# A change to a kernel

A Trainium2 kernel in Tile for eight cores. Each change is traced through the code before it is run; then its result is given, and at the end why.

## The inputs

From the reference program:

~~~python
kernel_name = 'mk_seq_postln_d2_jaxref_r8_db498f'
~~~

The reference program's inputs, by name, type and shape, before any split over the cores:

~~~text
L0_attn_x: bfloat16 [1, 1024, 256]
L0_attn_Wqkv: bfloat16 [256, 768]
L0_attn_bqkv: bfloat16 [768]
L0_attn_Wo: bfloat16 [256, 256]
L0_attn_bo: bfloat16 [256]
L0_ffn_w_gate: bfloat16 [256, 1024]
L0_ffn_w_up: bfloat16 [256, 1024]
L0_ffn_w_down: bfloat16 [1024, 256]
L1_attn_in_proj_w: bfloat16 [1024, 256]
L1_attn_conv_w: bfloat16 [512, 4]
L1_attn_conv_b: bfloat16 [512]
L1_attn_x_proj_w: bfloat16 [48, 512]
L1_attn_dt_proj_w: bfloat16 [512, 16]
L1_attn_dt_proj_b: bfloat16 [512]
L1_attn_A_log: bfloat16 [512, 16]
L1_attn_D: bfloat16 [512]
L1_attn_out_proj_w: bfloat16 [256, 512]
L1_ffn_gate_w: bfloat16 [16, 256]
L1_ffn_w_gate_up: bfloat16 [16, 256, 352]
L1_ffn_w_down: bfloat16 [16, 176, 256]
L1_ffn_shared_gate_up: bfloat16 [256, 704]
L1_ffn_shared_down: bfloat16 [352, 256]
~~~

## The kernel

This version passes the check below. Parts that the changes do not touch are left out, as marked.

~~~python
import numpy as np
import concourse.bass as bass
from concourse import mybir
AF = mybir.ActivationFunctionType
ALU = mybir.AluOpType
BF = mybir.dt.bfloat16
F16 = mybir.dt.float16
F32 = mybir.dt.float32
I32 = mybir.dt.int32
GROUPS = [list(range(8))]
EPS = 1e-5
MASK = -1e30
STEPS = [[0], [1], [2], [3], [4, 5], [6, 7]]
def input_shard_spec():
    return {"L1_attn_A_log": (("core_a", "core_b", "hbm"), None)}
def _tables():
    import ml_dtypes
    bf = ml_dtypes.bfloat16
    p = np.arange(128)
    mk = np.zeros((8, 128, 128), np.float32)
    for r in range(8):
        k = np.maximum(0, -((-(p - r)) // 8))
        for q in range(4):
            mk[r, 32 * q + k, p] = 1.0
    mr = np.zeros((128, 2, 16), np.float32)
    for q in range(4):
        for k in range(17):
            mr[32 * q + k, :, :] = np.where(k > np.arange(16), MASK, 0.0)[None]
    mx = np.zeros((128, 240), np.float32)
    for q in range(4):
        for k in range(17):
            mx[32 * q + k] = np.where(k > np.arange(240) - 112, MASK, 0.0)
    ident = np.eye(128, dtype=np.float32)
    sel = np.zeros((128, 8, 8, 16), np.float32)
    for g in range(8):
        for j in range(8):
            sel[8 * g + j, g, j, :] = 1.0
            sel[64 + 8 * g + j, g, j, :] = 1.0
    selbc = np.zeros((128, 8, 16), np.float32)
    for base in (0, 32):
        for n in range(16):
            selbc[base + n, :, n] = 1.0
    sely = np.zeros((128, 4, 32), np.float32)
    for j in range(8):
        for n in range(16):
            for g in range(4):
                sely[16 * j + n, g, 8 * g + j] = 1.0
    hs = np.zeros((128, 8), np.float32)
    hs[np.arange(128), np.arange(128) // 16] = 1.0
    big = np.concatenate(
        [ident, mr.reshape(128, 32), hs, sel.reshape(128, 1024), selbc.reshape(128, 128), mx], axis=1
    )
    return mk.astype(bf), big.astype(bf), np.concatenate([ident, sely.reshape(128, 128)], 1).astype(np.float32)
def hi_view(ap2d):
    return ap2d.bitcast(BF).rearrange("p (n two) -> p n two", two=2)[:, :, 1]
def kernel(tc, ins, outs):
    nc = tc.nc
    V, S, G, T = nc.vector, nc.scalar, nc.gpsimd, nc.tensor
    out = outs[0]
    mk_np, big_np, idf_np = _tables()
    mk_d = nc.inline_tensor(mk_np, name="tab_mk")
    big_d = nc.inline_tensor(big_np, name="tab_big")
    idf_d = nc.inline_tensor(idf_np, name="tab_idf")
    pid = nc.sync.partition_id()
    with tc.sbuf_pool(name="w", bufs=1) as wp, tc.sbuf_pool(name="rot", bufs=3) as rp, tc.psum_pool(
        name="ps", bufs=5
    ) as pp:
        def ps(shape=(128, 512), dt=F32):
            return pp.tile(list(shape), dt, name="ps", tag="ps")
        def pacc(shape=(128, 4, 128), dt=F32):
            return pp.tile(list(shape), dt, name="pacc", tag="pacc", bufs=3)
        def sb(shape, dt, name):
            return wp.tile(list(shape), dt, name=name)
        order = tc.manual_schedule(engines={mybir.EngineType.PE})
        order.__enter__()
        acm = tc.sbuf_pool(name="attn", bufs=1)
        ap_ = acm.__enter__()
        def sa(shape, dt, name):
            return ap_.tile(list(shape), dt, name=name)
        ones = sb([128, 512], BF, "ones")
        V.memset(ones[:], 1.0)
        dma = nc.sync.dma_start
        x = ins["L0_attn_x"][0]
        xall = sa([128, 8, 256], BF, "xall")
        big = sb([128, 128 + 40 + 1024 + 128 + 240], BF, "big")
        wqkv = sa([128, 2, 768], BF, "wqkv")
        adma = nc.scalar.dma_start
        xown = sb([128, 256], BF, "xown")
        bkc = sb([128, 2], BF, "bkc")
        brow = sb([1, 768], BF, "brow")
        mk = sb([128, 128], BF, "mk")
        wqkv_d = ins["L0_attn_Wqkv"].rearrange("(k p) n -> p k n", p=128)
        for h in range(2):
            dma(out=xall[:, 2 * h : 2 * h + 2, :], in_=x[256 * h : 256 * h + 256].rearrange("(k p) c -> p k c", p=128))
        adma(out=big[:, 0:168], in_=big_d[:, 0:168])
        adma(out=wqkv[:, :, 0:256], in_=wqkv_d[:, :, 0:256])
        adma(out=wqkv[:, :, 256:512], in_=wqkv_d[:, :, 256:512])
        adma(out=brow[:], in_=ins["L0_attn_bqkv"].rearrange("(o n) -> o n", o=1))
        dma(out=xown[:], in_=x.rearrange("(i r) c -> r i c", r=8)[bass.ds(pid, 1)].rearrange("o i c -> (o i) c"))
        dma(out=xall[:, 4:8, :], in_=x[512:1024].rearrange("(k p) c -> p k c", p=128))
        dma(out=bkc[:], in_=ins["L0_attn_bqkv"][256:512].rearrange("(k p) -> p k", p=128))
        dma(out=mk[:], in_=mk_d[bass.ds(pid, 1)].rearrange("o p s -> (o p) s"))
        dma(out=wqkv[:, :, 512:768], in_=wqkv_d[:, :, 512:768])
        wg = sb([128, 2, 1024], BF, "wg")
        dma(out=wg[:], in_=ins["L0_ffn_w_gate"].rearrange("(k p) n -> p k n", p=128))
        wo = sa([128, 4, 256], BF, "wo")
        V.memset(wo[:], 0.0)
        bvq = sa([128, 4], BF, "bvq")
        V.memset(bvq[:], 0.0)
        bv_d = ins["L0_attn_bqkv"][512:768].rearrange("(c g e h) -> c e h g", c=2, g=4, e=2)
        for q in range(4):
            dma(out=bvq[32 * q : 32 * q + 16, :], in_=bv_d[q // 2, q % 2])
        wo_d = ins["L0_attn_Wo"].rearrange("(c g e h) m -> c e h g m", c=2, g=4, e=2)
        for c in range(2):
            for e in range(2):
                q = 2 * c + e
                for hl in range(2):
                    dma(out=wo[32 * q + 16 * hl : 32 * q + 16 * hl + 16, :, :], in_=wo_d[c, e])
        borow = sb([1, 256], BF, "borow")
        dma(out=borow[:], in_=ins["L0_attn_bo"].rearrange("(o n) -> o n", o=1))
        idf = sb([128, 256], F32, "idf")
        dma(out=idf[:], in_=idf_d[:, :])
        wu = sb([128, 2, 1024], BF, "wu")
        dma(out=wu[:], in_=ins["L0_ffn_w_up"].rearrange("(k p) n -> p k n", p=128))
        wd = sb([128, 2, 4, 256], BF, "wd")
        dma(out=wd[:], in_=ins["L0_ffn_w_down"].rearrange("(f p j) m -> p f j m", f=2, j=4))
        dma(out=big[:, 168:1560], in_=big_d[:, 168:1560])
        win = sb([128, 8, 256], BF, "win")
        for zz in range(2):
            for c in range(4):
                src = ins["L1_attn_in_proj_w"][512 * zz : 512 * zz + 512].rearrange(
                    "(s c a) k -> c s a k", c=4, a=16
                )
                dma(out=win[:, 4 * zz + c, :], in_=src[c])
        wout = sb([128, 2, 512], BF, "wout")
        dma(out=wout[:], in_=ins["L1_attn_out_proj_w"].rearrange("(k p) d -> p k d", p=128))
        xpw = sb([48, 512], BF, "xpw")
        dma(out=xpw[:], in_=ins["L1_attn_x_proj_w"][:, :])
        sgu = sb([128, 2, 704], BF, "sgu")
        dma(out=sgu[:], in_=ins["L1_ffn_shared_gate_up"].rearrange("(k p) n -> p k n", p=128))
        egu = sb([128, 2, 16, 352], BF, "egu")
        def load_egu(k):
            dma(out=egu[:, k], in_=ins["L1_ffn_w_gate_up"].rearrange("e (k p) n -> k p e n", p=128)[k])
        dtw = sb([128, 4, 16], BF, "dtw")
        for c in range(4):
            dma(out=dtw[:, c, :], in_=ins["L1_attn_dt_proj_w"].rearrange("(s c a) r -> c s a r", c=4, a=16)[c])
        load_egu(0)
        dtT = sb([81, 4, 128], BF, "dtT")
        for c in range(4):
            dma(
                out=dtT[80:81, c, :].rearrange("o (s a) -> o s a", a=16),
                in_=ins["L1_attn_dt_proj_b"].rearrange("(o s c a) -> c o s a", o=1, c=4, a=16)[c],
            )
        cwb = sb([128, 4, 4], BF, "cwb")
        cbb = sb([128, 2, 4], BF, "cbb")
        for c in range(4):
            dma(out=cwb[:, c, :], in_=ins["L1_attn_conv_w"].rearrange("(s c a) k -> c s a k", c=4, a=16)[c])
        load_egu(1)
        for c in range(4):
            dma(
                out=cbb[:, 0, c : c + 1],
                in_=ins["L1_attn_conv_b"].rearrange("(s c a o) -> c s a o", c=4, a=16, o=1)[c],
            )
            dma(out=cbb[:, 1, c : c + 1], in_=ins["L1_attn_D"].rearrange("(s c a o) -> c s a o", c=4, a=16, o=1)[c])
        alog = sb([128, 8], BF, "alog")
        dma(out=alog[:], in_=ins["L1_attn_A_log"].rearrange("(g j) n -> (j n) g", g=8))
        edn = sb([128, 22, 256], BF, "edn")
        dma(out=edn[:], in_=ins["L1_ffn_w_down"].rearrange("e i m -> (e i) m").rearrange("(k p) m -> p k m", p=128))
        gw = sb([16, 256], BF, "gw")
        dma(out=gw[:], in_=ins["L1_ffn_gate_w"][:, :])
        sdn = sb([128, 3, 256], BF, "sdn")
        dma(out=sdn[:, 0:2, :], in_=ins["L1_ffn_shared_down"][0:256].rearrange("(k p) n -> p k n", p=128))
        dma(out=sdn[0:96, 2, :], in_=ins["L1_ffn_shared_down"][256:352])
        ident = big[:, 0:128]
        mr = big[:, 128:160]
        hsel = big[:, 160:168]
        sel = big[:, 168:1192].rearrange("p (g m) -> p g m", g=8)
        selbc = big[:, 1192:1320]
        mxt = big[:, 1320:1560]
        identf = idf[:, 0:128]
        sely = idf[:, 128:256].rearrange("p (g m) -> p g m", g=4)
        ident16 = sb([128, 128], F16, "ident16")
        V.tensor_copy(ident16[:], ident)
        zeros = sb([1, 512], BF, "zeros")
        V.memset(zeros[:], 0.0)
        zq = sb([128, 32], BF, "zq")
        V.memset(zq[:], 0.0)
        warmact = sb([1, 1], F32, "warmact")
        mhalf = sb([128, 1], F32, "mhalf")
        G.memset(mhalf[:], -0.5)
        def layernorm(y, name):
            st = rp.tile([128, 6], F32, name=name + "st", tag="lnst")
            mv = rp.tile([128, 2], F32, name=name + "mv", tag="lnmv")
            ve = rp.tile([128, 1], F32, name=name + "ve", tag="lnve")
            rs = rp.tile([128, 1], F32, name=name + "rs", tag="lnrs")
            V.bn_stats(st[:], y)
            V.bn_aggr(mv[:], st[:])
            V.tensor_scalar(ve[:], mv[:, 1:2], EPS, None, ALU.add)
            G.tensor_tensor(rs[:], ve[:], mhalf[:], ALU.pow)
            return mv, rs
        def transpose_split(xn, dst_hi, dst_lo, pst):
            for k in range(2):
                T.transpose(pst[:, k, :], xn[:, 128 * k : 128 * k + 128], identf)
            S.copy(dst_hi, pst[:])
            V.tensor_tensor(dst_lo, pst[:], dst_hi, ALU.subtract)
        PE_ONLY = {mybir.EngineType.PE}
        xT = sa([128, 2, 1024], BF, "xT")
        xoT = sb([128, 2, 128], BF, "xoT")
        bkf = sb([128, 2], F32, "bkf")
        wq = sa([128, 2, 2, 256], BF, "wq")
        brq = sb([1, 2, 256], BF, "brq")
        qh = sa([128, 2, 2, 128], BF, "qh")
        ql = sa([128, 2, 2, 128], BF, "ql")
        kh = sa([128, 2, 1024], BF, "kh")
        kl = sa([128, 2, 1024], BF, "kl")
        vv = sa([128, 8, 16, 32], BF, "vv")
        def warm(n):
            p = ps()
            for _ in range(n):
                T.matmul(p[0:32, :], ones[:, 0:32], ones[:], start=True, stop=True)
        def keep(t_, start=False):
            for q in range(4):
                T.matmul(
                    t_[32 * q : 32 * q + 32, :], zq[:], ones[:], start=start, stop=True, skip_group_check=True
                )
        def xtrans(h):
            pt = (ps if h else pacc)((128, 2, 4, 128), BF)
            for b in range(4):
                for k in range(2):
                    T.transpose(pt[:, k, b, :], xall[:, 4 * h + b, 128 * k : 128 * k + 128], ident)
            for k in range(2):
                (V.tensor_copy if k + h == 0 else S.copy)(
                    xT[:, k, 512 * h : 512 * h + 512], pt[:, k].rearrange("p b s -> p (b s)")
                )
        def qtrans():
            pt = pacc((128, 2, 128), BF)
            for k in range(2):
                T.transpose(pt[:, k, :], xown[:, 128 * k : 128 * k + 128], ident)
            V.tensor_copy(xoT[:], pt[:])
        def qproj():
            pq = pacc((128, 2, 2, 128))
            for c in range(2):
                for e in range(2):
                    for k in range(2):
                        T.matmul(
                            pq[:, c, e, :], wq[:, k, e, 128 * c : 128 * c + 128], xoT[:, k, :], start=(k == 0), stop=False
                        )
                    T.matmul(
                        pq[:, c, e, :], brq[:, e, 128 * c : 128 * c + 128], ones[0:1, 0:128], start=False, stop=True
                    )
            S.copy(qh[:], pq[:])
            S.activation(qsq[:], qh[:].rearrange("p c e t -> p (c e t)"), AF.Square)
            V.tensor_tensor(ql[:], pq[:], qh[:], ALU.subtract)
        def kproj(c, h):
            p = ps()
            for k in range(2):
                T.matmul(
                    p[:],
                    wqkv[:, k, 256 + 128 * c : 384 + 128 * c],
                    xT[:, k, 512 * h : 512 * h + 512],
                    start=(k == 0),
                    stop=(k == 1),
                )
            hs = kh[:, c, 512 * h : 512 * h + 512]
            S.activation(hs, p[:], AF.Identity, bias=bkf[:, c : c + 1])
            V.scalar_tensor_tensor(
                kl[:, c, 512 * h : 512 * h + 512], p[:], bkf[:, c : c + 1], hs, ALU.add, ALU.subtract
            )
        def vproj(b2):
            p = ps((128, 2, 256))
            for b in range(2):
                kb = 2 * b2 + b
                for k in range(2):
                    T.matmul(
                        p[:, b, :], xT[:, k, 128 * kb : 128 * kb + 128], wqkv[:, k, 512:768], start=(k == 0), stop=(k == 1)
                    )
            dst = vv[:, 2 * b2 : 2 * b2 + 2]
            pv = p[:].rearrange("p b (h d) -> p b h d", d=16)
            S.copy(dst[:, :, :, 0:16], pv)
            V.tensor_tensor(dst[:, :, :, 16:32], pv, dst[:, :, :, 0:16], ALU.subtract)
        def scores(step, negm=None):
            banks = []
            for pair in ((0, 1), (2, 3)):
                banks += [ps(), ps()]
                off = 0
                for kb in step:
                    tt = 128 - 16 * kb
                    ks = slice(128 * kb, 128 * kb + 128)
                    qs = slice(16 * kb, 128)
                    def dst(g, c):
                        return banks[g][:, off + 2 * c * tt : off + 2 * (c + 1) * tt].rearrange("p (e t) -> p e t", e=2)
                    for c in range(2):
                        for n, (ka, qa) in enumerate(((kh, qh), (kl, qh), (kh, ql))):
                            for g in pair:
                                rows = slice(32 * g, 32 * g + 32)
                                first = n == 0 and off == 0 and c == 0
                                T.matmul(
                                    dst(g, c), ka[rows, c, ks], qa[rows, c, :, qs], start=first, stop=True,
                                    skip_group_check=not first,
                                )
                    for g in pair:
                        rows = slice(32 * g, 32 * g + 32)
                        T.matmul(
                            banks[g][:, off : off + 4 * tt].rearrange("p (q t) -> p q t", q=4)[:, :, 0:16],
                            mk[rows, :],
                            mr[rows, :].rearrange("p (o t) -> p o t", t=16)[:, 0:1, :].broadcast_to([32, 4, 16]),
                            start=False,
                            stop=True,
                            skip_group_check=True,
                        )
                    if negm is not None:
                        for c in range(2):
                            for g in pair:
                                T.matmul(
                                    dst(g, c),
                                    ones[32 * g : 32 * g + 2, 0:128],
                                    negm[32 * g : 32 * g + 2, 2 * c : 2 * c + 2, qs],
                                    start=False,
                                    stop=True,
                                    skip_group_check=True,
                                )
                    off += 4 * tt
            return banks
        def softnum(step, banks, n0, guard=None, between=None):
            pe = ap_.tile([128, 2048], F32, name="pe", tag="pe", bufs=3)
            pb = pe[:].bitcast(BF).rearrange("p (n two) -> p n two", two=2)
            for g in range(4):
                off = 0
                for kb in step:
                    tt = 128 - 16 * kb
                    def cut(t):
                        return t[:, 4 * off : 4 * off + 16 * tt].rearrange("p (q g t) -> p q g t", q=4, g=4)[:, :, g, :]
                    S.activation(
                        cut(pe[:]),
                        banks[g][:, off : off + 4 * tt].rearrange("p (q t) -> p q t", q=4),
                        AF.Exp,
                        scale=okk[:, kb : kb + 1] if guard is None else 1.0,
                    )
                    eng = G if (n0 + g) % 3 == 2 else V
                    eng.tensor_tensor(cut(pb[:, :, 0]), cut(pe[:]), cut(pb[:, :, 1]), ALU.subtract)
                    off += 4 * tt
                if between is not None:
                    between(g)
            return (pb,)
        def cuts(step, pb):
            off = 0
            for kb in step:
                tt = 128 - 16 * kb
                yield kb, pb[:, off : off + 16 * tt].rearrange("p (q g t) two -> p q g t two", q=4, g=4)
                off += 16 * tt
        def weighted(step, pb, po, pl):
            for kb, v in cuts(step, pb):
                for g in range(4):
                    for q in range(4):
                        T.matmul(
                            po[g // 2][32 * q : 32 * q + 32, g % 2, 16 * kb : 128, :],
                            vv[:, kb, 8 * (q // 2) + 2 * g + q % 2, :],
                            v[:, q, g],
                            start=(kb == 0 and g % 2 == 0),
                            stop=True,
                            skip_group_check=True,
                        )
            for kb, v in cuts(step, pb):
                for two in range(2):
                    for q in range(4):
                        T.matmul(
                            pl[32 * q : 32 * q + 32, 16 * kb : 128, :],
                            ones[:, 0:32],
                            v[:, q, :, :, two].rearrange("p g t -> p t g"),
                            start=(kb == 0 and two == 0),
                            stop=True,
                            skip_group_check=True,
                        )
        rec = rp.tile([128, 128, 4], F32, name="rec", tag="big", bufs=18)
        oT = rp.tile([128, 4, 128], F32, name="oT", tag="big", bufs=18)
        osum = rp.tile([128, 4, 128], F32, name="osum", tag="big", bufs=18)
        oTl = sb([128, 512], BF, "oTl")
        def acc_tiles():
            po = [pacc() for _ in range(2)]
            pl = pacc()
            return [
                t_[:].rearrange("p a x -> p (a x)").rearrange("p (g t two) -> p g t two", g=2, two=2) for t_ in po
            ], pl[:].rearrange("p a x -> p (a x)").rearrange("p (t g) -> p t g", g=4)
        def finish_cols(pl, kb):
            ts = slice(16 * kb, 16 * kb + 16)
            V.reciprocal(rec[:, ts], pl[:, ts])
        bkcol = bkc
        G.memset(wq[:], 0.0)
        G.memset(brq[:], 0.0)
        V.tensor_copy(bkf[:], bkcol[:])
        for e in range(2):
            for k in range(2):
                V.tensor_scalar(
                    wq[:, k, e, :].rearrange("p (h e d) -> p h e d", e=2, d=16)[:, :, e, :],
                    wqkv[:, k, 0:256].rearrange("p (h e d) -> p h e d", e=2, d=16)[:, :, e, :],
                    0.25,
                    None,
                    ALU.mult,
                )
# ... lines 400 to 417 left out
        def square_k(eng, k0, k1):
            ks = slice(128 * k0, 128 * k1)
            eng.tensor_tensor(ksq[:, :, ks], kh[:, :, ks], kh[:, :, ks], ALU.mult)
        def bound_q():
            p = ps((128, 2, 128))
            for e in range(2):
                T.matmul(
                    p[:], ones[:, 0:128], qsq[:].rearrange("p (c e t) -> p c e t", c=2, e=2)[:, :, e, :],
                    start=(e == 0), stop=(e == 1),
                )
            V.tensor_reduce(qmax[:], p[:], mybir.AxisListType.XY, ALU.max)
        def norm_k(k0, k1):
            p = ps()
            for kb in range(k0, k1):
                for c in range(2):
                    T.matmul(
                        p[:, 16 * kb + 8 * c : 16 * kb + 8 * c + 8], ksq[:, c, 128 * kb : 128 * kb + 128], hsel,
                        start=(kb == k0 and c == 0), stop=True, skip_group_check=True,
                    )
            V.tensor_reduce(
                kmax[:, k0:k1], p[:, 16 * k0 : 16 * k1].rearrange("p (k h) -> p k h", h=16), mybir.AxisListType.X, ALU.max
            )
        def check_k(k0, k1):
            V.tensor_scalar(okk[:, k0:k1], kmax[:, k0:k1], qmax[:], 5625.0, ALU.mult, ALU.is_le)
        def raise_flag():
            p = ps()
            T.matmul(p[0:1, 0:8], ones[:, 0:1], okb[:], start=True, stop=True)
            S.activation(cnt[:], p[0:1, 0:8], AF.Copy, accum_out=csum[:])
            G.tensor_scalar(flag[:], csum[:], 1023.5, None, ALU.is_lt)
        def late_check():
            norm_k(4, 8)
            check_k(4, 8)
            V.tensor_copy(okb[:], okk[:])
# ... lines 451 to 464 left out
        def early_check():
            norm_k(1, 4)
            check_k(1, 4)
        x1 = sb([128, 256], F32, "x1")
        x2 = sb([128, 256], F32, "x2")
        def attend(extra=None, negm=None):
# ... lines 471 to 504 left out
            for i in range(2):
                gs = slice(2 * i, 2 * i + 2)
                V.tensor_tensor(osum[:, gs], po[i][:, :, :, 1], osum[:, gs], ALU.add)
            for kb in pend[0]:
                finish_cols(pl, kb)
# ... lines 510 to 528 left out
            warm(5)
            mv, rs = layernorm(py[:], "ln1")
            V.tensor_scalar(x1[:], py[:], mv[:, 0:1], rs[:], ALU.subtract, ALU.mult)
        def row_max():
            mt = ap_.tile([128, 4, 128], BF, name="mt")
            negm = ap_.tile([128, 4, 128], BF, name="negm")
            V.memset(mt[:], 0.0)
            for c in range(2):
                for e in range(2):
                    for g in range(4):
                        rows = slice(32 * g, 32 * g + 32)
                        mm = rp.tile([128, 2], F32, name="mm", tag="mm", bufs=2)
# ... lines 541 to 590 left out
        def gate_up(f):
            pg = ps((128, 4, 128))
            pu = ps((128, 4, 128))
            for dstt, wv in ((pg, wgv), (pu, wuv)):
                for n, (hl, k) in enumerate(P4):
                    for j in range(4):
                        first = n == 0 and j == 0
                        T.matmul(
                            dstt[:, j, :], wv[:, k, f, j, :], x1T[:, hl, k, :], start=first, stop=True,
                            skip_group_check=not first,
                        )
            return pg, pu
        def sparse_act(f, pg, pu):
            sg = rp.tile([128, 4, 128], F32, name="sg", tag="big", bufs=18)
            h = rp.tile([128, 4, 128], F32, name="h", tag="big", bufs=18)
            kk = rp.tile([128, 4, 128], F32, name="kk", tag="big", bufs=18)
# ... lines 607 to 613 left out
            mx = rp.tile([128, 2, 128], F32, name="mx", tag="mx", bufs=2)
            mn = rp.tile([128, 2, 128], F32, name="mn", tag="mn", bufs=2)
            V.tensor_tensor(mx[:], kp[:, :, 0, :], kp[:, :, 1, :], ALU.max)
            V.tensor_tensor(mn[:], kp[:, :, 0, :], kp[:, :, 1, :], ALU.min)
            t1 = rp.tile([128, 128], F32, name="t1", tag="t1", bufs=2)
            t2 = rp.tile([128, 128], F32, name="t2", tag="t2", bufs=2)
# ... lines 620 to 622 left out
            msk = rp.tile([128, 4, 128], F32, name="msk", tag="big", bufs=18)
# ... lines 624 to 626 left out
            hm = rp.tile([128, 4, 128], F32, name="hm", tag="big", bufs=18)
            hl_ = rp.tile([128, 4, 128], BF, name="hl", tag="hl", bufs=2)
# ... lines 629 to 642 left out
        def prep_small():
            G.tensor_copy(cw[:], cwb[:])
            G.tensor_copy(cb[:], cbb[:])
        def prep_diag(eng, c):
            for k in range(4):
                eng.tensor_scalar(diag[:, c, k, :], ident, cw[:, c, k : k + 1], None, ALU.mult)
            eng.tensor_scalar(diag[:, c, 4, :], ident, cb[:, 0, c : c + 1], None, ALU.mult)
        def prep_win(k):
            pt = ps((128, 8, 128), BF)
            for b in range(8):
                T.transpose(pt[:, b, :], win[:, b, 128 * k : 128 * k + 128], ident)
            S.copy(winT[:, k], pt[:])
        def prep_xp():
            pt = pacc((128, 4, 48), BF)
            for c in range(4):
                T.transpose(pt[:, c, :], xpp[:, c].rearrange("e s a -> e (s a)"), ident[0:48, 0:48])
            for i in range(3):
                S.copy(xpT[:, :, 32 * i : 32 * i + 16], pt[:, :, 16 * ((i + 1) % 3) : 16 * ((i + 1) % 3) + 16])
            pt = pacc((16, 4, 128), BF)
            for c in range(4):
                T.transpose(pt[:, c, :], dtw[:, c, :], ident)
            S.copy(dtT[64:80], pt[:])
        def prep_out():
            pt = ps((128, 4, 256), BF)
            for c in range(4):
                for k in range(2):
                    T.transpose(pt[:, c, 128 * k : 128 * k + 128], wop[:, k, c].rearrange("p s a -> p (s a)"), ident)
            S.copy(woutT[:], pt[:])
            pt = ps((128, 2, 16), BF)
            for k in range(2):
                T.transpose(pt[:, k, :], gw[:, 128 * k : 128 * k + 128], ident[0:16, 0:16])
            S.activation(gwT[:], pt[:], AF.Copy, scale=0.5)
# ... lines 675 to 679 left out
        def ffn(main):
# ... lines 681 to 687 left out
            if main:
                S.activation(nega[:], alog[:], AF.Exp)
                V.tensor_scalar(nega[:], nega[:], -1.0, None, ALU.mult)
            S.activation(warmact[:], mhalf[0:1], AF.Silu)
            pgu = [gate_up(f) for f in range(2)]
            acts = [sparse_act(0, *pgu[0])]
# ... lines 694 to 722 left out
            aorder.__exit__(None, None, None)
            mv, rs = layernorm(py[:], "ln2")
            V.tensor_scalar(x2[:], py[:], mv[:, 0:1], rs[:], ALU.subtract, ALU.mult)
        prep_diag(G, 0)
        prep_diag(G, 1)
# ... lines 728 to 757 left out
        def sm_(shape, dt, name):
            return mp.tile(list(shape), dt, name=name)
# ... lines 760 to 785 left out
        def zproj(c):
            dst = pz[:, c, :].rearrange("p (i r) -> p i r", r=8)
            for n, (hl, k) in enumerate(P4):
                T.matmul(dst, winT[:, k, 4 + c, :], rv[:, hl, k, 1:17, :], start=(n == 0), stop=(n == 3))
# ... lines 790 to 813 left out
        S.activation(zs[:], pz[:], AF.Silu)
        S.activation(warmact[:], mhalf[0:1], AF.Softplus)
        xah = hi_view(xa[:].rearrange("p c t -> p (c t)"))
        px = ps((128, 128))
# ... lines 818 to 831 left out
        dts = rp.tile([128, 4, 128], F32, name="dts", tag="big", bufs=18)
# ... lines 833 to 837 left out
        us = rp.tile([128, 4, 128], F32, name="us", tag="big", bufs=18)
        def flat(t):
            return t.rearrange("p c t -> p (c t)")
# ... lines 841 to 843 left out
        S.copy(flat(usnd[:, 0]), hi_view(flat(us[:])))
        S.activation(warmact[:], mhalf[0:1], AF.Exp)
        V.tensor_tensor(flat(usnd[:, 1]), flat(us[:]), hi_view(flat(us[:])), ALU.subtract)
        dall = sm_([128, 8, 128], BF, "dall")
# ... lines 848 to 885 left out
        def bc_rep(h):
            for base, rep_ in ((0, brep), (32, crep)):
                p = ps()
                for hl in range(2):
                    T.matmul(
                        p[:].rearrange("p (r t) -> p r t", r=4),
                        selbc[base : base + 16, :],
                        bcall[base : base + 16, 4 * h : 4 * h + 4, hl, :],
                        start=(hl == 0),
                        stop=(hl == 1),
                    )
                S.copy(rep_[:, 512 * h : 512 * h + 512], p[:])
# ... lines 898 to 910 left out
        POOL_U = (4, 7, 10, 13)
        st = {}
        def bcast(n, rows):
            h, g = units[n]
            p = ps()
            T.matmul(p[:], sel[:, g, :], rows[:, 512 * h : 512 * h + 512], start=True, stop=True)
            return p
        def big(name):
            return rp.tile([128, 512], F32, name=name, tag="big", bufs=18)
        def do_spread(n):
            st[n, "p1"] = bcast(n, dfl)
            if n not in POOL_U:
                st[n, "p2"] = bcast(n, ufl)
        def do_pool_db(n):
            h, g = units[n]
            p = bcast(n, ufl)
            uc = big("uc")
            db = big("db")
            S.copy(uc[:], p[:])
            G.tensor_tensor(db[:], uc[:], brep[:, 512 * h : 512 * h + 512], ALU.mult)
            st[n, "db"] = db
        def do_exp(n):
            h, g = units[n]
            da = big("da")
            S.activation(da[:], st.pop((n, "p1"))[:], AF.Exp, scale=nega[:, g : g + 1])
            st[n, "da"] = da
        def do_db(n):
            h, g = units[n]
            if n not in POOL_U:
                db = big("db")
                V.tensor_tensor(db[:], st.pop((n, "p2"))[:], brep[:, 512 * h : 512 * h + 512], ALU.mult)
                st[n, "db"] = db
        def do_scan(n):
            h, g = units[n]
            hh = big("hs")
            V.tensor_tensor_scan(
                hh[:],
                st.pop((n, "da"))[:],
                st.pop((n, "db"))[:],
                0.0 if h == 0 else last[:, g : g + 1],
                ALU.mult,
                ALU.add,
            )
            prev[g] = hh
            if h == 0:
                S.copy(last[:, g : g + 1], hh[:, 511:512])
        def do_hc(n):
            h, g = units[n]
            hc = big("hc")
            cr = crep[:, 512 * h : 512 * h + 512]
            for cs in PIECES if n >= 13 else (slice(0, 512),):
                (V if n == 15 else G).tensor_tensor(hc[:, cs], prev[g][:, cs], cr[:, cs], ALU.mult)
            st[n, "hc"] = hc
        PIECES = (slice(0, 256), slice(256, 512))
        def collect(n, cs=slice(0, 512)):
            h, g = units[n]
            q = 2 * h + g // 4
            T.matmul(
                pyvf[32 * q : 32 * q + 32, cs],
                sely[:, g % 4, :],
                st[n, "hc"][:, cs],
                start=(g % 4 == 0),
                stop=(g % 4 == 3),
                skip_group_check=True,
            )
# ... lines 976 to 1023 left out
        S.copy(ysb[:, 512:1024], pyvf[64:128, :])
        S.activation(warmact[:], mhalf[0:1], AF.Silu)
        warm(9)
        yrc = sm_([128, 4, 128], F32, "yrc")
# ... lines 1028 to 1033 left out
        py = pyo
        yg = rp.tile([128, 512], F32, name="yg", tag="big", bufs=18)
# ... lines 1036 to 1046 left out
        warm(5)
        mv, rs = layernorm(py[:], "ln3")
        x3 = sb([128, 256], F32, "x3")
        V.tensor_scalar(x3[:], py[:], mv[:, 0:1], rs[:], ALU.subtract, ALU.mult)
        x3T = sb([128, 2, 2, 128], F16, "x3T")
        pt = ps((128, 2, 128))
# ... lines 1053 to 1069 left out
        py = pacc((128, 256))
        sgs = sb([128, 352], F32, "sgs")
        def shared():
            for k in range(2):
                T.matmul(pu[:, 0:352], x3T[:, 0, k, :], sgu[:, k, 352:704], start=(k == 0), stop=(k == 1))
            S.activation(sgs[:], pg[:, 0:352], AF.Silu)
        def shared_mult():
            V.tensor_tensor(hmo[:, 2816:3168], sgs[:], pu[:, 0:352], ALU.mult)
        shared()
        den = sb([128, 16], F32, "den")
        V.tensor_scalar(den[:], th[:], 1.0, None, ALU.add)
        V.reciprocal(den[:], den[:])
        shared_mult()
        ex = sb([128, 16], F32, "ex")
        sm = sb([128, 1], F32, "sm")
        V.scalar_tensor_tensor(ex[:], th[:], -1.0, den[:], ALU.add, ALU.mult, accum_out=sm[:])
        rsm = sb([128, 1], F32, "rsm")
        V.reciprocal(rsm[:], sm[:])
# ... lines 1088 to 1090 left out
        def expert(e):
            p = pacc((128, 512)) if e % 4 == 2 else ps()
            for k in range(2):
                T.matmul(p[:, 0:352], x3T[:, 0, k, :], egu[:, k, e, :], start=(k == 0), stop=(k == 1))
            se = rp.tile([128, 176], F32, name="se", tag="se", bufs=3)
            S.activation(se[:], p[:, 0:176], AF.Silu)
            V.scalar_tensor_tensor(
                hmo[:, 176 * e : 176 * e + 176], se[:], comb[:, e : e + 1], p[:, 176:352], ALU.mult, ALU.mult
            )
# ... lines 1100 to 1103 left out
        def turn(b):
            blk = batches[b]
            pt = ps((128, 8, 128), BF)
            hT = mp.tile([128, 8, 128], BF, name="hT", tag="hT", bufs=5)
# ... lines 1108 to 1119 left out
        def down(b):
            for i, (c0, w, wt) in enumerate(batches[b]):
                T.matmul(py[:], hTs[b][0:w, i, :], wt[0:w], start=False, stop=True, skip_group_check=True)
# ... lines 1123 to 1130 left out
        after = {
            3: [lambda: turn(0)],
            5: [lambda: down(0)],
            6: [lambda: turn(1)],
            8: [lambda: down(1)],
            11: [lambda: turn(2)],
# ... lines 1137 to 1144 left out
        torder.__exit__(None, None, None)
        mv, rs = layernorm(py[:], "ln4")
        x4 = sb([128, 256], BF, "x4")
        V.tensor_scalar(x4[:], py[:], mv[:, 0:1], rs[:], ALU.subtract, ALU.mult)
        fin = sm_([128, 8, 256], BF, "fin")
        with tc.collective(replica_groups=GROUPS, shared_outs=[fin[:]], sems=2) as cc:
# ... lines 1151 to 1165 left out
~~~

## The check

Each version is built for the chip and then run in the instruction-level simulator with its race detector on. The run must end, and the outputs must be finite and agree with the reference within bounds. A version can fail by a data race, a semaphore race, a deadlock, NaN or inf, wrong values, a read of memory that it has not written, or a refusal by the build. The simulator fills memory that was never written with NaN and refuses most reads of bytes that still belong to an earlier tile. Tile gives a tile its slot at its first write; tiles of one tag take their slots in the order in which the code first writes them, while other ready work may be reordered; a deadlock over slots is found when the kernel is built.

## Change 1, to the kernel above

~~~diff
--- before.py
+++ after.py
@@ -195,8 +195,7 @@
             rs = rp.tile([128, 1], F32, name=name + "rs", tag="lnrs")
             V.bn_stats(st[:], y)
             V.bn_aggr(mv[:], st[:])
-            V.tensor_scalar(ve[:], mv[:, 1:2], EPS, None, ALU.add)
-            G.tensor_tensor(rs[:], ve[:], mhalf[:], ALU.pow)
+            G.tensor_scalar(rs[:], mv[:, 1:2], EPS, -0.5, ALU.add, ALU.pow)
             return mv, rs
         def transpose_split(xn, dst_hi, dst_lo, pst):
             for k in range(2):
~~~

### Trace

1. There is one hunk, inside `layernorm`. It removes `V.tensor_scalar(ve[:], mv[:, 1:2], EPS, None, ALU.add)` and `G.tensor_tensor(rs[:], ve[:], mhalf[:], ALU.pow)`, and adds `G.tensor_scalar(rs[:], mv[:, 1:2], EPS, -0.5, ALU.add, ALU.pow)`. Touched buffers are `mv` [128,2], `rs` [128,1] and `ve` [128,1] under tags `lnmv`, `lnrs` and `lnve` of pool `rot` (bufs=3), with `mhalf` read less often. No PSUM bank is touched by the added line, and no semaphore is written by hand.

2. Arithmetic. Before: ve = var + 1e-5, then rs = ve ** mhalf, with `G.memset(mhalf[:], -0.5)`. After: op0 is add with EPS and op1 is pow with -0.5, so rs = (var + 1e-5) ** -0.5. Is the operand order reversed anywhere? The form is out, in, scalar1, scalar2, op0, op1. `V.tensor_scalar(x1[:], py[:], mv[:, 0:1], rs[:], ALU.subtract, ALU.mult)` shows the same order, with the tensor as the left operand, since (py - mean) * rs is the norm. The base is therefore the variance term and the exponent is -0.5. For var = 1 both versions give about 0.999995; for var = 0 both give about 316.2. Variance from `bn_aggr` is non-negative up to rounding, and the base is the same fp32 value as before, so no new NaN source appears.

3. Operand memory. `mv` and `rs` both come from `rp.tile(..., F32)`, and `rp` is `tc.sbuf_pool`, so the Pool engine reads and writes SBUF only. The PSUM source `py[:]` is still read by `V.bn_stats(st[:], y)` alone. The Trainium skill's PSUM page bars GpSimd from PSUM; the new line stays clear of that. The slice `mv[:, 1:2]` starts 4 bytes into a fp32 tile, which is element-aligned.

4. Is the instruction legal on Pool? `G.tensor_scalar(flag[:], csum[:], 1023.5, None, ALU.is_lt)` and `prep_diag(G, 0)`, which reaches `eng.tensor_scalar(...)`, establish the instruction on this engine with one op. The removed `G.tensor_tensor(..., ALU.pow)` establishes pow on this engine. The two-op form with immediates is seen on V but not on G in the printed lines. The Trainium skill does not say whether Pool takes add followed by pow in one tensor_scalar. No printed line refuses it, but this stays a residual build risk.

5. Who writes `mv[:, 1:2]` before G reads it? `V.bn_aggr(mv[:], st[:])` writes both columns. The new reader is on a different engine, so it needs a cross-engine wait. Formerly V to G went through `ve`; now it goes through `mv`. Both are tracked tiles, and Tile forms the RAW edge from the access history. No `tile_critical` surrounds the call. The cross-engine edge is thus built, not inherited from the removed line.

6. Slot reuse, calls ln1 to ln4. Calls 1, 2 and 3 first-write `lnmv` slots 0, 1 and 2; call 4 needs slot 0 again. The release of ln1's `mv` now waits for G's pow as well as V's x1 line. The x1 line itself reads `rs`, which G wrote, so it already follows the pow. By ln4 that is long past. `lnrs` keeps its order: G writes, V reads, and call 4 waits for x1. There is no cycle: V bn_aggr, G pow, V normalise.

7. `ve` is still created by `rp.tile` but is never written or read. Is that a read of unwritten bytes? The added line names `mv`, and no printed reader of `ve` remains, so NaN fill cannot reach an output. With slots given at first write, no `lnve` slot is ever claimed, so the tag cannot block.

8. `mhalf` keeps a reader: `S.activation(warmact[:], mhalf[0:1], AF.Silu)` and its siblings. Its memset still stands, and those reads remain ordered after it. Other `layernorm` callers shown use only the returned `mv, rs`, whose names and shapes are unchanged. Left-out lines cannot reach the local `ve`.

9. Neighbours. On Pool, the instruction reads and writes partition p only, so each core stays within its own 16 partitions; the skill's warning about one core reading another core's previous output does not apply. On V, `bn_aggr` is now followed by the normalise, which waits for G through `rs`.

10. Weighing. Values, ordering, slots and memory all close. The riskiest new access is Pool's read of `mv[:, 1:2]` straight after `V.bn_aggr(mv[:], st[:])`, closed by Tile's edge on that tile. The one open point is a build refusal of the two-op pow form on Pool, which nothing printed supports. The forecast is that the version should pass.

Verdict before the run: it passes the check (chance of passing: 66 in 100).

### Result

The version was refused by the build.

~~~text
AssertionError: tensor_scalar on nc.gpsimd: op0=add and op1=pow must each be one of bypass, add, subtract, mult, max, min, is_equal, is_gt, is_ge, is_le, is_lt, the Pool engine's TENSOR_SCALAR op set (neuron-cc: NCC_IXCG966 "Instruction engine check failed (Pool)"; a bit-vector op pair is a Vector-engine-only form there, NCC_IBIR766). not_equal and the bit-vector ops run on nc.vector.tensor_scalar; divide, pow, mod and abs_max on neither engine's tensor_scalar
~~~

## Trying a fix

The build refuses a `tensor_scalar` on `nc.gpsimd` with op0=add and op1=pow. Both must come from the Pool engine's listed set; add is in it, pow is not, and the message rules pow out of `nc.vector.tensor_scalar` too. The line is the added `G.tensor_scalar(rs[:], mv[:, 1:2], EPS, -0.5, ALU.add, ALU.pow)` in `layernorm`. Step 4 left this form open as a build risk; the pow it took from the removed line was established only for `tensor_tensor`. A repair can form (var + EPS) ** -0.5 with pow in `G.tensor_tensor`, the form that passed before. Moving the line to V would be refused as well. Adding EPS on Pool into `ve`, then raising it to `mhalf` there, keeps the change's aim: V stops at `bn_aggr`, and Pool reads `mv` directly.

~~~diff
--- before.py
+++ after.py
@@ -196,5 +196,6 @@
             V.bn_stats(st[:], y)
             V.bn_aggr(mv[:], st[:])
-            G.tensor_scalar(rs[:], mv[:, 1:2], EPS, -0.5, ALU.add, ALU.pow)
+            G.tensor_scalar(ve[:], mv[:, 1:2], EPS, None, ALU.add)
+            G.tensor_tensor(rs[:], ve[:], mhalf[:], ALU.pow)
             return mv, rs
         def transpose_split(xn, dst_hi, dst_lo, pst):
~~~

Add is in the Pool set, and `G.tensor_scalar(flag[:], csum[:], 1023.5, None, ALU.is_lt)` shows the one-op form building there. The pow line is the one that passed. `mv`, `ve` and `rs` are SBUF tiles whose read-after-write edges Tile draws, and each Pool core reads only partitions it wrote itself. `lnve` is written again, with its 3 slots as before. The remaining risk is a left-out schedule order that one more Pool instruction disturbs, which is small. Chance of passing: 94 in 100.

The patched version passed the check.

The run confirms that the build accepts add alone in Pool's `tensor_scalar` and that the outputs stay in bounds; the patched version was not run on a chip. The patch cures the fault for the check. It gives up the fusion: `ve` stays and Pool runs two instructions. The forecast's "each Pool core reads only partitions it wrote itself" holds for `ve`, but `mv` is written by Vector and covered by Tile's edge.

## Why change 1 failed

The deciding rule comes from the message: the builder tests each op of a `tensor_scalar` against the set of the engine that issues it, and two ops in one instruction are no objection in themselves. Before the change the kernel kept within it, because Vector's `tensor_scalar` did only the add and pow ran in Pool's `tensor_tensor`, a different instruction.

On a chip. The build refuses this version, so no program exists and nothing reaches a chip.

The trace in hindsight. Step 4 went wrong. It joined two precedents, the one-op `tensor_scalar` on Pool and pow in Pool's `tensor_tensor`, as if an op legal in one Pool instruction were legal in another. It also put the doubt in the wrong place, on the two-op form. Its remark that the two-op form with immediates is seen on V is not borne out either: each printed two-op `V.tensor_scalar` takes at least one tile scalar, such as `qmax[:]` or `mv[:, 0:1]`. Step 10 then named the refusal as the one open point but set it aside as one "which nothing printed supports". Two smaller slips have no part in the refusal. Step 3 says that `py[:]` is read by `V.bn_stats(st[:], y)` alone, but the normalise line that step 2 quotes reads it too, also on Vector. Step 6 counts one call per name, but the calls of `attend` and `ffn` stand in left-out lines, so the printed code does not show that count.

The printed code held a hint: a [128,1] tile `mhalf` is filled with -0.5 and kept as a tensor operand for pow, where an immediate would have been shorter. Every `tensor_scalar` on `G` printed in the kernel before the change uses mult or a comparison. That raises suspicion; the op list itself appears only in the message.

The refused version never ran, so its result does not test the arithmetic, memory, ordering and slot steps. The patched version passed with the same formula and with Pool reading `mv[:, 1:2]` straight after `bn_aggr`, which agrees with steps 2 and 5 and with what step 3 says of Pool's operands. Step 7, on an unused `ve`, no longer applies there, since `ve` is written and read again.

To carry over. When an edit moves an ALU op such as pow from `tensor_tensor` to `tensor_scalar`, check that op against the engine's set for the new instruction. Legality in another instruction on the same engine does not carry over.
